# A change to a kernel

A Trainium2 kernel in raw Bass. Each change is traced through the code before it is run; then its result is given, and at the end why.

## The inputs

From the reference program:

~~~python
kernel_name = 'mk_xattn_seq_d1_seqx_r4_cb2d96'
~~~

The reference program's inputs, by name, type and shape:

~~~text
x: float32 [16, 512, 256]
ctx_1024: float32 [16, 1601, 256]
L0_xattn_Wq: float32 [256, 256]
L0_xattn_bq: float32 [256]
L0_xattn_Wk: float32 [256, 256]
L0_xattn_bk: float32 [256]
L0_xattn_Wv: float32 [256, 256]
L0_xattn_bv: float32 [256]
L0_xattn_Wo: float32 [256, 256]
L0_xattn_bo: float32 [256]
L0_xattn_W1: float32 [256, 1024]
L0_xattn_b1: float32 [1024]
L0_xattn_W2: float32 [1024, 256]
L0_xattn_b2: float32 [256]
L0_xattn_ln_q_g: float32 [256]
L0_xattn_ln_q_b: float32 [256]
L0_xattn_ln_ff_g: float32 [256]
L0_xattn_ln_ff_b: float32 [256]
~~~

## The kernel

This version passes the check below. Parts that the changes do not touch are left out, as marked.

~~~python
from contextlib import ExitStack
import concourse.bass as bass
from concourse import mybir
F32 = mybir.dt.float32
BF16 = mybir.dt.bfloat16
I32 = mybir.dt.int32
ACT = mybir.ActivationFunctionType
ALU = mybir.AluOpType
AX = mybir.AxisListType
P = 128
B, LQ, D = 16, 512, 256
LK = 1601
H, DH = 16, 16
FF = 1024
EPS = 1e-5
KC = D // P
FM = FF // P
KT = (LK + P - 1) // P
LAST = LK - (KT - 1) * P
CHUNK = 512
NCH = (LK + CHUNK - 1) // CHUNK
QT = LQ // P
HH = H // 2
UNITS = KT * 2
PARTS = 3
K_ROWS = (0, 0, 0, 1, 1, 2)
Q_ROWS = (0, 1, 2, 0, 1, 0)
STACK = 16 * len(K_ROWS)
ROWS = STACK + PARTS
VH = DH + 1
VW = VH * HH
QH = LQ // 2
# ... lines 33 to 35 left out
N_LOADS = 3 + 3 + 2 + 16
def keys_in(t):
    return P if t < KT - 1 else LAST
def width(c):
    return min(CHUNK, LK - c * CHUNK)
# ... lines 41 to 61 stand in the diff
FIRST = tuple(in_order(p, TURN) for p in PREPARE)
BOTH = tuple(in_order(p, f, TURN) for p, f in zip(PREPARE, FINISH))
LAST_BATCH = (BOTH[0],) + tuple(in_order(f, TURN) for f in FINISH[1:3]) + (FINISH[3],)
PER_BATCH = sum(map(len, BOTH))
PROLOGUE = ([(0, "ctx", (c, kc)) for c in range(NCH) for kc in range(KC)] + [(0, "k", 0), (0, "k", 1)]
            + [(0, "v", 0), (0, "k", 2), (0, "v", 1), (0, "k", 3), (0, "v", 2), (0, "x", 0), (0, "x", 1), (0, "q", 0), (0, "v", 3)]
            + [(1, "k", c) for c in range(NCH)] + [(1, "q", 0)])
BESIDE_MAXIMA = NCH + 1
# ... lines 70 to 81 stand in the diff
    return [step[2:] for step in steps].index((kind, arg))
def products(kind, arg):
# ... lines 84 to 95 stand in the diff
    return found
M_ROWS = QT * 4
TAIL = width(NCH - 1)
M_STEPS = [step for r in range(M_ROWS) for step in [(r, c) for c in range(NCH - 1)] + [(r, None)] * (r % 4 == 3)]
PER_TILE = len(M_STEPS) // KT
assert PER_TILE * KT == len(M_STEPS) and len(M_STEPS) % 2 == 0
M_END = 20
OWN = M_END // 2 * PER_TILE
EARLY = len(M_STEPS) - OWN
# ... lines 105 to 109 left out
def maxima(b, q, slot):
    ahead, m = (1, EARLY + slot) if slot < OWN else (2, slot - OWN)
    if isinstance(b, int) and b == B - 1 and q + ahead >= 4:
        return None
    return b + (q + ahead) // 4, (q + ahead) % 4, m
COST = {"scores": 512, "pv": 2048, "v": 512, "ctx": 256, "x": 256, "h": 256, "turn": 128, "k": 2048, "q": 2048,
        "wo": 1024, "w1": 1024, "w2": 1024}
def plan(steps, opening=False):
    units, slot = [], -EARLY if opening else 0
    for t in range(KT):
        per_tile = PER_TILE + AHEAD * (opening and t < EARLY // AHEAD)
        work = []
        for u in (2 * t, 2 * t + 1):
            work += [(u, "scores", j) for j in range(2)]
            work += [(u, "side", product) for product in products_at(steps, u)]
            work += [(u, "pv", None)] * (u % 2)
        costs = [COST[what[1] if kind == "side" else kind] for _, kind, what in work]
        done, placed, tile = 0, 0, {2 * t: [], 2 * t + 1: []}
        for (u, kind, what), cost in zip(work, costs):
# ... lines 129 to 133 left out
        units += [tile[2 * t], tile[2 * t + 1]]
    return units
# ... lines 136 to 138 left out
class Tally:
    def __init__(self, sem):
        self.sem, self.start, self.here, self.loop = sem, 0, 0, None
    def inc(self, ins):
        self.here += 1
        ins.then_inc(self.sem, 1)
# ... lines 145 to 157 left out
def xattn_kernel(nc, x, ctx, wq, bq, wk, bk, wv, bv, wo, bo, w1, b1, w2, b2, gq, cq, gf, cf, out):
    with ExitStack() as stack:
        def sb(name, shape, dt=F32):
            return stack.enter_context(nc.sbuf_tensor(name, shape, dt))
        def sem(name):
            return stack.enter_context(nc.semaphore(name))
        ident = sb("ident", [P, P])
        wq_sb = sb("wq_sb", [P, KC, D])
        wk_sb = sb("wk_sb", [P, KC, D])
        wv_sb = sb("wv_sb", [P, KC, D])
        wo_sb = sb("wo_sb", [P, 2, D])
        w1_sb = sb("w1_sb", [P, KC, FF])
        w2_sb = sb("w2_sb", [P, FM, D])
        bq_c = sb("bq_c", [P, KC])
        bk_c = sb("bk_c", [P, KC])
        bv_col = sb("bv_col", [P, 2])
        b1_c = sb("b1_c", [P, FM])
        half_b1 = sb("half_b1", [P, FM])
        gq_c, cq_c, gf_c, cf_c = (sb(n, [P, KC]) for n in ("gq_c", "cq_c", "gf_c", "cf_c"))
        bo_row = sb("bo_row", [P, D])
        b2_row = sb("b2_row", [P, D])
        ctx_nat = sb("ctx_nat", [P, 2, 4, D])
        ctxT = sb("ctxT", [P, KC, LK])
        x_nat = sb("x_nat", [P, QT, D])
        qnT = sb("qnT", [P, KC, LQ])
        whole = sb("whole", [P, 2, CHUNK])
        rest = sb("rest", [P, CHUNK])
# ... lines 185 to 189 left out
        chunk_max = sb("chunk_max", [P, M_ROWS, NCH])
        neg_max = sb("neg_max", [P, QT, 4])
        neg_parts = sb("neg_parts", [P, QT, PARTS, 4], BF16)
# ... lines 193 to 199 left out
        stats = sb("stats", [P, QT, 6])
        moments = sb("moments", [P, QT, 2])
        rstd, half_var, newton = (sb(n, [P, QT]) for n in ("rstd", "half_var", "newton"))
        resid = [sb(f"resid{i}", [P, 2, D]) for i in range(2)]
        h_nat = sb("h_nat", [P, 2, D])
        hT = sb("hT", [P, KC, QH])
        tanh_sb = sb("tanh_sb", [P, 2 * QH])
        ffT = sb("ffT", [P, FM, QH])
        scores = stack.enter_context(nc.psum_tensor("scores", [P, 4 * LQ], F32))
        o_ps = stack.enter_context(nc.psum_tensor("o_ps", [P, LQ], F32))
# ... lines 210 to 216 stand in the diff
        late_h = probs[:, 0, 4 * QH:6 * QH].rearrange("p (t d) -> p t d", d=D)
        hT_of, ffT_of, h_of = [hT, late_hT], [ffT, late_ff], [h_nat, late_h]
        def late_bank(step):
            return late_banks[LATE_ACT.index(step) % LATE_RING] if step in LATE_ACT else late_sums[LATE_DVE.index(step)]
# ... lines 221 to 236 left out
        side_read = sem("side_read")
        late_ready = sem("late_ready")
        late_read = sem("late_read")
        late_added = sem("late_added")
        split = sem("split")
        pool_seq = sem("pool_seq")
# ... lines 243 to 256 left out
        h_ready = sem("h_ready")
        mlp_biased = sem("mlp_biased")
        silu_done = sem("silu_done")
# ... lines 260 to 269 left out
        def per_quarter(n, b, q, more):
            return b * (4 * n) + (n * q + more)
# ... lines 272 to 289 left out
        def _(sp):
            def column(dst, src, n, landed):
                with nc.allow_non_contiguous_dma(reason="a bias, once"):
                    sp.dma_start(dst[:, 0:n], src.rearrange("(c p) -> p c", p=P)).then_inc(landed, 16)
            def load_ctx(b, c):
                if b == 0 and c >= 2:
                    dst = ffT[:, 4 * (c - 2):4 * (c - 2) + 4, :]
# ... lines 297 to 299 left out
                    else:
                        sp.dma_start(dst[0:LAST, 0, :], ctx[b, CHUNK * c:LK, :]).then_inc(ctx_beside[c - 2], 16)
# ... lines 302 to 304 left out
                else:
                    sp.dma_start(ctx_nat[0:LAST, c % 2, 0, :], ctx[b, CHUNK * c:LK, :]).then_inc(ctx_landed[c % 2], 16)
# ... lines 307 to 312 left out
            def repeat(b, g):
                wait_apart(sp, placed[g], (b + 1) * (16 * PLACED))
                heads = slice(4 * (g % 2), 4 * (g % 2) + 4)
                for dst, rows in ((k_stack[g // 2], K_ROWS), (q_stack[g // 2], Q_ROWS)):
                    for slot, part in enumerate(rows):
                        first = rows.index(part)
                        if slot != first:
                            sp.dma_start(dst[16 * slot:16 * slot + 16, heads, :],
                                         dst[16 * first:16 * first + 16, heads, :]).then_inc(stack_landed[g], 16)
            def fill_stacks(b, s):
                wait_apart(sp, scores_ready, per_quarter(UNITS, b, 2 * s - 2, 0))
# ... lines 324 to 331 left out
            def place_shift(q, start, k):
                wait_apart(sp, side_read, step_value(start, k))
# ... lines 334 to 338 left out
            def store_y(b, hf, start, k):
                if start is None:
                    sp.wait_ge(late_added, k)
                else:
                    sp.wait_ge(side_read, step_value(start, k))
                sp.dma_start(out[b, QH * hf:QH * (hf + 1), :].rearrange("(t p) d -> p t d", p=P), resid[hf][:, :, :])\
                    .then_inc(y_stored[hf], 16)
            def prologue():
# ... lines 347 to 353 left out
                for dst, src, n in ((bk_c, bk, KC), (bq_c, bq, KC), (gq_c, gq, KC), (cq_c, cq, KC)):
                    column(dst, src, n, loaded_first)
                sp.dma_start(wv_sb[:, :, :], wv.rearrange("(c p) n -> p c n", p=P)).then_inc(loaded, 16)
                for dst, src in ((bo_row, bo), (b2_row, b2)):
                    sp.dma_start(dst[:, :], src.partition_broadcast(P)).then_inc(loaded, 16)
                for e in range(2):
                    for j in range(4):
                        first = 32 * j + 16 * e
                        rows = wo.rearrange("(g e j d) n -> e j d g n", g=2, e=2, j=4)[e, j]
                        sp.dma_start(wo_sb[first:first + 16, :, :], rows).then_inc(loaded, 16)
                        with nc.allow_non_contiguous_dma(reason="a bias, once"):
                            sp.dma_start(bv_col[first:first + 16, :],
                                         bv.rearrange("(g e j d) -> e j d g", g=2, e=2, j=4)[e, j]).then_inc(loaded, 16)
                for dst, src in ((w1_sb, w1), (w2_sb, w2)):
                    sp.dma_start(dst[:, :, :], src.rearrange("(c p) n -> p c n", p=P)).then_inc(loaded, 16)
                for dst, src, n in ((b1_c, b1, FM), (gf_c, gf, KC), (cf_c, cf, KC)):
                    column(dst, src, n, loaded)
                sp.wait_ge(split, NCH)
# ... lines 372 to 377 left out
            def quarter(b, q, start, steps):
                last = isinstance(b, int) and b == B - 1
                kinds = [step[2:] for step in steps]
# ... lines 381 to 384 left out
                if q == 1 and not last:
                    load_ctx(b + 1, 0)
                    load_ctx(b + 1, 1)
                    load_x(b + 1)
                    for c in (2, 3):
                        wait_apart(sp, side_ready, step_value(start, kinds.index(("ctx", (c - 2, KC - 1)))))
                        load_ctx(b + 1, c)
# ... lines 392 to 409 stand in the diff
        @block.gpsimd
        def _(pool):
            seq = Tally(pool_seq)
            def read_parts(b, s, start, k, use):
                n, w = 5 * s + use, width(use) if use < NCH else LQ
                parts, off = (k_parts, CHUNK * use) if use < NCH else (q_parts, 0)
                src, first, second = whole[:, n % 2, 0:w], parts[:, 0, off:off + w], parts[:, 1, off:off + w]
                pool.wait_ge(side_read, step_value(start, k))
                wait(pool, split, b * 10 + n)
                seq.inc(nc.gpsimd.tensor_tensor(rest[:, 0:w], src, first, ALU.subtract))
                seq.inc(nc.gpsimd.tensor_tensor(second, src, first, ALU.subtract))
                pool.wait_ge(pool_seq, seq.value)
                nc.gpsimd.tensor_tensor(parts[:, 2, off:off + w], rest[:, 0:w], second, ALU.subtract).then_inc(split, 1)
            def follow(ins):
                seq.inc(ins)
                wait_apart(pool, pool_seq, seq.value)
            def normalise(src, dst, tiles, ready, first=0):
                y, v, t = (m[:, first:first + tiles] for m in (rstd, half_var, newton))
                for _ in range(3):
                    follow(nc.gpsimd.tensor_tensor(t, y, y, ALU.mult))
                    follow(nc.gpsimd.tensor_tensor(t, t, v, ALU.mult))
                    follow(nc.gpsimd.tensor_scalar(t, t, 1.5, None, ALU.add))
                    follow(nc.gpsimd.tensor_tensor(y, y, t, ALU.mult))
                for n in range(tiles):
                    last = nc.gpsimd.tensor_scalar(dst[:, n, :], src[:, n, :], moments[:, first + n, 0:1],
                                                   rstd[:, first + n:first + n + 1],
                                                   ALU.subtract, ALU.mult)
                last.then_inc(ready, 1)
            def normalise_x(b):
                pool.wait_ge(x_guessed, b + 1)
                normalise(x_nat, x_nat, QT, xn_ready)
            def normalise_sum(b, hf, late=0):
                pool.wait_ge(h_guessed, b * 2 + (hf + 1))
                normalise(resid[hf], h_of[late], 2, h_ready, 2 * late)
            def add_output_bias(b, hf):
                pool.wait_ge(resid_landed[hf], b * 16 + 16)
                nc.gpsimd.tensor_tensor(resid[hf][:, :, :], resid[hf][:, :, :],
                                        bo_row[:, :].unsqueeze(1).broadcast_to((P, 2, D)),
                                        ALU.add).then_inc(resid_ready, 1)
            def add_mlp_bias(b, hf):
                pool.wait_ge(h_ready, b * 2 + (hf + 1))
                nc.gpsimd.tensor_tensor(resid[hf][:, :, :], resid[hf][:, :, :],
                                        b2_row[:, :].unsqueeze(1).broadcast_to((P, 2, D)),
                                        ALU.add).then_inc(mlp_biased, 1)
            def scale_group(b, q):
                pool.wait_ge(inverted, per_quarter(1, b, q, 1))
                if q % 2 == 0:
                    nc.gpsimd.tensor_tensor(attT[:, q // 2, :], o_sb[:, :], denom[:, :], ALU.mult).then_inc(att_ready, 1)
                else:
# ... lines 459 to 468 stand in the diff
                pool.affine_select(out=ident[:, :], in_=ident[:, :], compare_op=ALU.not_equal, fill=1.0, base=0,
                                   pattern=[[-1, P]], channel_multiplier=1).then_inc(ident_made, 1)
                pool.wait_ge(ident_made, 2)
                pool.tensor_copy(ident_bf[:, :], ident[:, :]).then_inc(ident_made, 1)
# ... lines 473 to 475 left out
                for n, (s, kind, arg) in enumerate(PROLOGUE):
                    if (s, kind) == (0, "q") or s == 1:
                        read_parts(0, s, (0, 0), n, arg if kind == "k" else NCH)
                pool.wait_ge(bo_made, 1)
# ... lines 480 to 488 stand in the diff
                    scale_group(b - 1, 3)
                if ("wo", 0) in kinds:
                    for hf in range(2):
                        add_output_bias(b - 1, hf)
                    for hf in range(2):
                        normalise_sum(b - 1, hf)
                        add_mlp_bias(b - 1, hf)
# ... lines 496 to 502 stand in the diff
                scale_group(B - 1, 3)
                for hf in range(2):
                    normalise_sum(B - 1, hf, hf)
                    add_mlp_bias(B - 1, hf)
            walk(pool, prologue, quarter, epilogue, [(seq, POOL_SEQ_PER_BATCH)])
        @block.scalar
        def _(act):
            def halves_step(src, kind, arg, ff, tanh, h):
                if kind == "h":
                    for kc in range(KC):
                        last = nc.scalar.activation(h[:, kc, :], src[:, QH * kc:QH * (kc + 1)], ACT.Identity,
                                                    bias=cf_c[:, kc:kc + 1], scale=gf_c[:, kc:kc + 1])
                    return last
                for half in range(2):
                    m = 2 * arg[1] + half
                    cols = slice(QH * half, QH * (half + 1))
                    nc.scalar.activation(ff[:, m, :], src[:, cols], ACT.Identity, bias=half_b1[:, m:m + 1], scale=0.5)
                    last = nc.scalar.activation(tanh[:, cols], src[:, cols], ACT.Tanh, bias=half_b1[:, m:m + 1], scale=0.5)
                return last
            def late_step(n, kind, arg):
                act.wait_ge(late_ready, LATE.index((kind, arg)) + 1)
                hf = arg if kind == "h" else arg[0]
                turn = 0 if kind == "h" else (4 * arg[0] + arg[1])
                if turn > 1:
                    act.wait_ge(silu_done, (B - 1) * 8 + turn - 1)
                halves_step(late_bank((kind, arg)), kind, arg, ffT_of[hf], late_tanh if turn % 2 else tanh_sb, hT_of[hf])\
                    .then_inc(late_read, 1)
            def side_step(b, s, start, k, kind, arg):
                if kind in ("wo", "w2"):
                    return
                act.wait_ge(side_ready, step_value(start, k))
                if kind == "ctx":
                    c, kc = arg
                    last = nc.scalar.copy(ctxT[:, kc, CHUNK * c:CHUNK * c + width(c)], side[:, 0:width(c)])
                elif kind == "turn":
                    last = nc.scalar.copy(shift_parts[:, :], side[0:4 * PARTS, :])
                elif kind == "x":
                    last = nc.scalar.activation(qnT[:, arg, :], side[:, :], ACT.Identity, bias=cq_c[:, arg:arg + 1],
                                                scale=gq_c[:, arg:arg + 1])
                elif kind == "h":
                    last = halves_step(side, kind, arg, ffT, tanh_sb, hT)
                elif kind == "v":
                    if arg == 0:
                        wait(act, pv_done, per_quarter(KT, b, 2 * s - 2, 0))
                    tiles, rows = tiles_in(arg), keys_in(tiles_in(arg)[-1])
                    dst = v_sb[s][0:rows, tiles[0]:tiles[-1] + 1, 0:VH * HH].rearrange("p t (h e) -> p t h e", e=VH)
                    last = nc.scalar.copy(dst[:, :, :, 0:DH], side[0:rows, 0:P * len(tiles)].rearrange(
                        "p (t h e) -> p t h e", t=len(tiles), e=DH))
                elif kind in ("k", "q"):
                    use = arg if kind == "k" else NCH
                    n, w = 5 * s + use, width(use) if use < NCH else LQ
                    parts, off = (k_parts, CHUNK * use) if kind == "k" else (q_parts, 0)
                    bias, scale = (bk_c[:, s:s + 1], 1.0) if kind == "k" else (bq_c[:, s:s + 1], 1.0 / DH ** 0.5)
                    if kind == "k" and arg == 0:
                        for g in (2 - 2 * s, 3 - 2 * s):
                            wait(act, placed[g], (b + s) * (16 * PLACED))
                    wait(act, split, b * 10 + (n - 1))
                    nc.scalar.activation(whole[:, n % 2, 0:w], side[:, 0:w], ACT.Identity, bias=bias, scale=scale)
                    last = nc.scalar.activation(parts[:, 0, off:off + w], side[:, 0:w], ACT.Identity, bias=bias,
                                                scale=scale)
                else:
                    hf, m2 = arg
                    if m2 > 0:
                        act.wait_ge(silu_done, b * 8 + (4 * hf + m2))
                    last = halves_step(side, kind, arg, ffT, tanh_sb, hT)
                last.then_inc(side_read, 1)
            def copy_group(b, q):
                act.wait_ge(pv_done, per_quarter(KT, b, q, KT))
                wait(act, att_ready, per_quarter(1, b, q, 0))
                nc.scalar.copy(o_sb[:, :], o_ps[:, :]).then_inc(o_copied, 1)
            def prologue():
                for n, (s, kind, arg) in enumerate(PROLOGUE):
# ... lines 575 to 583 left out
                        act.wait_ge(setup_done, 2)
                    side_step(0, s, (0, 0), n, kind, arg)
                    if (s, kind) == (0, "q"):
                        act.wait_ge(split, NCH + 1)
                        place(act, q_stack[0], q_parts, Q_ROWS, 0)
# ... lines 589 to 595 stand in the diff
                    if u == 2:
                        if q > 0:
                            copy_group(b, q - 1)
                        elif not (isinstance(b, int) and b == 0):
                            copy_group(b - 1, 3)
                    act.wait_ge(scores_ready, per_quarter(UNITS, b, q, u + 1))
                    if pair == 0:
                        wait(act, pv_done, per_quarter(KT, b, q, t - 1))
                    nc.scalar.activation(probs[0:rows, (q + t) % 2, 2 * LQ * pair:2 * LQ * (pair + 1)],
# ... lines 605 to 614 stand in the diff
                    late_step(n, kind, arg)
            walk(act, prologue, quarter, epilogue)
        @block.vector
        def _(dve):
            seq = Tally(dve_seq)
            def link(ins):
                seq.inc(ins)
                dve.wait_ge(dve_seq, seq.value)
            def take_moments(src, tiles, stage, guessed, free, first=0):
                y, v = (m[:, first:first + tiles] for m in (rstd, half_var))
                if stage == 0:
                    for n in range(tiles):
                        seq.inc(nc.vector.bn_stats(stats[:, first + n, :], src[:, n, :]))
                elif stage == 1:
# ... lines 629 to 631 left out
                    for n in range(tiles):
                        seq.inc(nc.vector.bn_aggr(moments[:, first + n, :], stats[:, first + n, :]))
                else:
                    dve.wait_ge(dve_seq, seq.value)
                    link(nc.vector.tensor_scalar(v, moments[:, first:first + tiles, 1], EPS, None, ALU.add))
# ... lines 637 to 658 stand in the diff
                    take_moments(resid[hf], 2, stage, h_guessed, [] if hf else [(h_ready, (B - 1) * 2)], 2 * hf)
            def late_silu(hf, m2):
                dve.wait_ge(late_read, LATE_ACT.index(("w1", (hf, m2))) + 1)
                z = ffT_of[hf][:, 2 * m2:2 * m2 + 2, :]
                t = (late_tanh if m2 % 2 else tanh_sb[:, :]).rearrange("p (m q) -> p m q", q=QH)
                nc.vector.scalar_tensor_tensor(z, t, 1.0, z, ALU.add, ALU.mult).then_inc(silu_done, 1)
            def sum_moments(b, start, k, hf, stage):
                if stage == 0:
                    dve.wait_ge(side_read, step_value(start, k))
                free = [(h_ready, b * 2 + hf)] if hf else [(xn_ready, b + 2)]
                take_moments(resid[hf], 2, stage, h_guessed, free)
            def finish_silu(b, start, k, arg):
                hf, m2 = arg
                dve.wait_ge(side_read, step_value(start, k))
                z = ffT[:, 2 * m2:2 * m2 + 2, :].rearrange("p m q -> p (m q)")
                nc.vector.scalar_tensor_tensor(z, tanh_sb[:, :], 1.0, z, ALU.add, ALU.mult).then_inc(silu_done, 1)
            def x_moments(b, stage):
# ... lines 676 to 679 left out
                take_moments(x_nat, QT, stage, x_guessed, free)
            def split_keys(c):
                w, off = width(c), CHUNK * c
                src, parts = whole[:, c % 2, 0:w], [k_parts[:, part, off:off + w] for part in range(PARTS)]
                dve.wait_ge(side_read, PROLOGUE.index((0, "k", c)) + 1)
# ... lines 685 to 689 left out
            def invert_denominators(b, q, stage):
                blocks = denom[:, :].rearrange("p (c r) -> p c r", r=32)
                if stage == 0:
                    dve.wait_ge(o_copied, per_quarter(1, b, q, 1))
                    seq.inc(nc.vector.transpose(denom[:, :], o_sb[:, :]))
                else:
                    dve.wait_ge(dve_seq, seq.value)
                    link(nc.vector.reciprocal(inverse[:, :, 1], blocks[:, :, DH - q % 2]))
                    first = 1 - q % 2
                    nc.vector.transpose(denom[:, :].rearrange("p (c e r) -> p c e r", e=2, r=DH),
                                        inverse[:, :, first:first + 2].unsqueeze(3).broadcast_to((P, LQ // 32, 2, DH)))\
                        .then_inc(inverted, 1)
            def read_rows(b, q, m):
                r, c = M_STEPS[m]
                dve.wait_ge(rows_ready, per_quarter(len(M_STEPS), b, q, m + 1))
                if c is None:
                    dst = chunk_max[:, r - 3:r + 1, NCH - 1]
                    src = rows_ps[:, m % 2, 0:4 * TAIL].rearrange("p (r k) -> p r k", k=TAIL)
                else:
                    dst, src = chunk_max[:, r, c:c + 1], rows_ps[:, m % 2, :]
                nc.vector.tensor_reduce(dst, src, AX.X, ALU.max).then_inc(rows_read, 1)
            def negate_maxima(b, q):
                dve.wait_ge(rows_read, per_quarter(len(M_STEPS), b, q, len(M_STEPS)))
# ... lines 713 to 720 left out
            def prologue():
# ... lines 722 to 724 left out
                for s in range(2):
                    nc.vector.memset(k_stack[s][STACK:ROWS, :, :], 1.0).then_inc(stack_ones, 1)
                    if s == 0:
                        for c in range(NCH):
# ... lines 729 to 737 left out
                nc.vector.tensor_tensor(bo_row[:, :], o_ps[:, 0:D], bo_row[:, :], ALU.add).then_inc(bo_made, 1)
# ... lines 739 to 741 left out
            def quarter(b, q, start, steps):
                first, last = (isinstance(b, int) and b == n for n in (0, B - 1))
                bm, qm = (b, q + 1) if q < 3 else (b + 1, 0)
                for u, work in enumerate(plan(steps, b == q == 0)):
# ... lines 746 to 748 left out
                    if u in (2, 3) and not (first and q == 0):
                        invert_denominators(*((b, q - 1) if q > 0 else (b - 1, 3)), u - 2)
                    if q == 1 and not last and X_UNIT <= u < X_UNIT + STAGES:
                        x_moments(b + 1, u - X_UNIT)
                    for k, kind, arg in at(steps, u - 1):
                        if kind == "w1":
                            finish_silu(b - 1, start, k, arg)
                    for k, (_, end, kind, arg) in enumerate(steps):
                        if kind == "wo" and end < u < end + STAGES:
# ... lines 758 to 760 left out
                    if u == M_END - 1 and not (last and q == 3):
                        negate_maxima(bm, qm)
                    for k, kind, arg in at(steps, u):
                        if kind in ("wo", "w2"):
                            add_step(b - 1, start, k, kind, arg)
                        if kind == "wo":
                            sum_moments(b - 1, start, k, arg, 0)
            def epilogue(start):
                for stage in range(2):
                    invert_denominators(B - 1, 3, stage)
                for hf in range(2):
                    late_sum("wo", hf)
                    late_moments(hf)
# ... lines 774 to 781 stand in the diff
            side_bank = side
# ... lines 783 to 792 stand in the diff
                            pe.wait_ge(late_read, LATE_ACT.index(("h", hf)) + 1)
                    if kind == "ctx":
                        if b == 0 and arg[0] >= 2:
                            pe.wait_ge(ctx_beside[arg[0] - 2], 16)
                        else:
                            pe.wait_ge(ctx_landed[arg[0] % 2], 16 if b == 0 else b * 32 - 16 + 16 * (arg[0] // 2 + 1))
                    elif kind == "turn":
                        pe.wait_ge(max_negated, b)
                    elif kind == "x":
                        pe.wait_ge(xn_ready, b + 1)
                    elif kind == "wo":
                        pe.wait_ge(att_ready, b * 4 + 4)
# ... lines 805 to 811 stand in the diff
                    place_of = ffT[:, 4 * (c - 2):4 * (c - 2) + 4, :] if b == 0 and c >= 2 else ctx_nat[:, c % 2, :, :]
                    ins = nc.tensor.transpose(side[:, P * t:P * t + rows], place_of[0:rows, t, P * j:P * (j + 1)],
                                              ident[0:rows, 0:rows])
                elif kind == "turn":
                    ins = nc.tensor.matmul(side[0:4 * PARTS, P * i:P * (i + 1)],
                                           neg_parts[:, i, :, :].rearrange("p a h -> p (a h)"), ident_bf[:, :],
                                           start=True, stop=True)
                elif kind == "x":
                    ins = nc.tensor.transpose(side[:, P * i:P * (i + 1)], x_nat[:, i, P * arg:P * (arg + 1)], ident[:, :])
                elif kind == "k":
                    ins = nc.tensor.matmul(side[:, 0:width(arg)], wk_sb[:, j, P * s:P * (s + 1)],
                                           ctxT[:, j, CHUNK * arg:CHUNK * arg + width(arg)],
                                           start=(j == 0), stop=(j == KC - 1))
                elif kind == "q":
                    ins = nc.tensor.matmul(side[:, :], wq_sb[:, j, P * s:P * (s + 1)], qnT[:, j, :],
                                           start=(j == 0), stop=(j == KC - 1))
                elif kind == "v":
                    rows, t = keys_in(i), i - 4 * arg
                    ins = nc.tensor.matmul(side[0:rows, P * t:P * (t + 1)], ctxT[:, j, P * i:P * i + rows],
                                           wv_sb[:, j, P * s:P * (s + 1)], start=(j == 0), stop=(j == KC - 1))
                elif kind == "wo":
                    q0 = QH * arg + P * i
                    ins = nc.tensor.matmul(side[:, D * i:D * (i + 1)], attT[:, j, q0:q0 + P], wo_sb[:, j, :],
                                           start=(j == 0), stop=(j == 1))
                elif kind == "h":
                    ins = nc.tensor.transpose(side[:, QH * i + P * j:QH * i + P * (j + 1)], h_of[hf][:, j, P * i:P * (i + 1)],
                                              ident[:, :])
                elif kind == "w1":
                    m = 2 * arg[1] + i
# ... lines 841 to 847 stand in the diff
            def side_step(b, s, start, k, kind, arg):
                todo = products(kind, arg)
                for n, product in enumerate(todo):
                    side_product(b, s, start, k, kind, arg, product, n, n == len(todo) - 1)
            def make_rows(b, q, m):
# ... lines 853 to 857 left out
                wait(pe, rows_read, per_quarter(len(M_STEPS), b, q, m - 1))
                for row in [r] if c is not None else range(r - 3, r + 1):
                    t, h = row // 4, 4 * (q % 2) + row % 4
                    k0, w, d0 = (CHUNK * c, CHUNK, 0) if c is not None else (CHUNK * (NCH - 1), TAIL, TAIL * (row - r + 3))
                    last = nc.tensor.matmul(rows_ps[:, m % 2, d0:d0 + w], q_stack[s][0:STACK, h, P * t:P * (t + 1)],
                                            k_stack[s][0:STACK, h, k0:k0 + w], start=True, stop=True)
                last.then_inc(rows_ready, 1)
            def make_scores(b, q, u, n):
                t, s = u // 2, q // 2
                if n == 0:
                    if u == 0:
                        pe.wait_ge(shift_landed, per_quarter(16 * PARTS, b, q, 16 * PARTS))
                    wait(pe, exp_done, per_quarter(UNITS, b, q, u - 1))
                j = 2 * (u % 2) + n
                h = 4 * (q % 2) + j
                ins = nc.tensor.matmul(scores[0:keys_in(t), LQ * j:LQ * (j + 1)],
                                       k_stack[s][:, h, P * t:P * t + keys_in(t)], q_stack[s][:, h, :],
                                       start=True, stop=True)
                if n == 1:
                    ins.then_inc(scores_ready, 1)
            def multiply_v(b, q, t):
                pe.wait_ge(exp_done, per_quarter(UNITS, b, q, 2 * t + 2))
                if t == 0:
                    wait(pe, o_copied, per_quarter(1, b, q, 0))
# ... lines 882 to 884 left out
                for j in range(4):
                    col = VH * (4 * (q % 2) + j) - DH * (q % 2)
                    last = nc.tensor.matmul(o_ps[32 * j:32 * j + 32, :], v_sb[q // 2][0:rows, t, col:col + 32],
                                            probs[0:rows, (q + t) % 2, LQ * j:LQ * (j + 1)],
                                            start=(t == 0), stop=(t == KT - 1))
                last.then_inc(pv_done, 1)
            def prologue():
                pe.wait_ge(ident_made, 3)
                m, beside = 0, len(PROLOGUE) - BESIDE_MAXIMA
                for n, (s, kind, arg) in enumerate(PROLOGUE):
# ... lines 895 to 898 left out
                    if n == beside:
                        pe.wait_ge(bv_spread, 3)
                        for g in range(2):
                            last = nc.tensor.matmul(o_ps[:, 0:D], probs[:, 0, P * g:P * (g + 1)], wo_sb[:, g, :],
                                                    start=(g == 0), stop=(g == 1))
                        last.then_inc(bo_product, 1)
# ... lines 905 to 908 left out
                    side_step(0, s, (0, 0), n, kind, arg)
                for m in range(m, len(M_STEPS)):
                    make_rows(0, 0, m)
                side_step(1, None, (0, BEFORE - 1), 0, "turn", 0)
                pe.wait_ge(stack_ones, 2)
# ... lines 914 to 920 stand in the diff
                            make_scores(b, q, u, arg)
                        elif what == "max":
# ... lines 923 to 935 stand in the diff
                            multiply_v(b, q - 1, KT - 1)
                        elif not (isinstance(b, int) and b == 0):
                            multiply_v(b - 1, 3, KT - 1)
            def epilogue(start):
                multiply_v(B - 1, 3, KT - 1)
                pe.wait_ge(rows_read, B * 4 * len(M_STEPS))
                pe.wait_ge(side_read, step_value(start, -1))
                for kind, arg in LATE:
                    todo = products(kind, arg)
                    for n, product in enumerate(todo):
                        side_product(B - 1, None, None, None, kind, arg, product, n, n == len(todo) - 1, late=True)
# ... lines 947 to 950 left out
def kernel(**inputs):
# ... lines 952 to 960 left out
    args.append(nc.dram_tensor("out", (B, LQ, D), F32, kind="ExternalOutput").ap())
    xattn_kernel(nc, *args)
    return run_bass_kernel_spmd(nc, [arrays], core_ids=[0]).results[0]["out"]
~~~

## The check

Each version is built for the chip and then run in the instruction-level simulator with its race detector on. The run must end, and the outputs must be finite and agree with the reference within bounds. A version can fail by a data race, a semaphore race, a deadlock, NaN or inf, wrong values, a read of memory that it has not written, or a refusal by the build. The simulator fills memory that was never written with NaN and refuses most reads of bytes that still belong to an earlier tile.

## Change 1, to the kernel above

~~~diff
--- before.py
+++ after.py
@@ -41,21 +41,22 @@
 def tiles_in(c):
     return range(4 * c, min(4 * c + 4, KT))
 PREPARE = (
-    [(0, 1, "v", 0), (2, 3, "v", 1), (4, 5, "v", 2), (11, 11, "v", 3)],
-    [(u, u, "ctx", (n // KC, n % KC)) for n, u in enumerate((0, 1, 2, 3, 5, 6, 7, 8))]
-    + [(12, 13, "k", 0), (14, 15, "k", 1), (16, 17, "k", 2), (18, 18, "k", 3), (19, 19, "x", 0), (20, 20, "x", 1),
-       (24, 24, "q", 0)],
-    [(0, 1, "v", 0), (2, 3, "v", 1), (4, 5, "v", 2), (6, 6, "v", 3)],
-    [(0, 1, "k", 0), (2, 3, "k", 1), (4, 5, "k", 2), (6, 6, "k", 3), (8, 9, "q", 0)],
+    [(0, 2, "v", (1, 0)), (3, 5, "v", (1, 1)), (9, 11, "v", (1, 2)), (12, 12, "v", (1, 3))],
+    [(u, u, "ctx", (n // KC, n % KC)) for n, u in enumerate((0, 1, 2, 3, 6, 7, 8, 9))]
+    + [(10, 11, "k", (0, 0)), (12, 13, "k", (0, 1)), (14, 15, "k", (0, 2)), (16, 16, "k", (0, 3)), (17, 17, "x", 0),
+       (18, 18, "x", 1), (19, 21, "q", 0)],
+    [(4, 6, "v", (0, 0)), (8, 9, "v", (0, 1)), (12, 14, "v", (0, 2)), (18, 18, "v", (0, 3)), (20, 21, "k", (1, 0)),
+     (23, 24, "k", (1, 1))],
+    [(0, 1, "k", (1, 2)), (2, 2, "k", (1, 3)), (5, 7, "q", 1)],
 )
-PREPARED = ((0, 1), (1, 0), (1, 0), (1, 1))
 FINISH = (
-    [(8, 9, "wo", 0), (18, 18, "h", 0), (20, 21, "wo", 1), (24, 24, "w1", (0, 0))],
-    [(10, 10, "w1", (0, 1))],
-    [(8, 8, "w1", (0, 2)), (10, 10, "w1", (0, 3)), (13, 15, "w2", 0), (17, 17, "h", 1), (18, 19, "w1", (1, 0)),
-     (20, 21, "w1", (1, 1))],
-    [(11, 12, "w1", (1, 2)), (14, 15, "w1", (1, 3)), (18, 20, "w2", 1)],
+    [(6, 8, "wo", 0), (15, 15, "h", 0), (16, 17, "wo", 1), (18, 19, "w1", (0, 0)), (20, 21, "w1", (0, 1)),
+     (23, 24, "w1", (0, 2))],
+    [(4, 5, "w1", (0, 3)), (23, 25, "w2", (0, 0))],
+    [(0, 3, "w2", (0, 1)), (7, 7, "h", 1), (10, 11, "w1", (1, 0)), (15, 17, "w1", (1, 1))],
+    [(3, 4, "w1", (1, 2)), (8, 10, "w1", (1, 3)), (12, 16, "w2", (1, 0)), (17, 21, "w2", (1, 1))],
 )
+FINISHING = ("wo", "h", "w1", "w2")
 TURN = [(22, 22, "turn", 0)]
 def in_order(*lists):
     return sorted(sum(lists, []), key=lambda step: step[:2])
@@ -70,12 +71,16 @@
 BEFORE = len(PROLOGUE) + 1
 LATER = BEFORE + sum(map(len, FIRST)) - PER_BATCH
 LATE = ([("wo", 0), ("wo", 1), ("h", 0)] + [("w1", (0, m)) for m in range(4)] + [("h", 1)]
-        + [("w1", (1, m)) for m in range(4)] + [("w2", 0), ("w2", 1)])
+        + [("w1", (1, m)) for m in range(4)] + [("w2", (hf, i)) for hf in range(2) for i in range(2)])
 LATE_ACT = [step for step in LATE if step[0] in ("h", "w1")]
 LATE_DVE = [step for step in LATE if step[0] in ("wo", "w2")]
 LATE_RING = 3
 def starts(first, quarters):
     return [first + sum(map(len, quarters[:q])) for q in range(4)]
+def half_of(kind, arg):
+    return arg if kind in ("k", "v") else (arg, 0) if kind == "q" else (None, arg)
+def batch_of(b, kind, arg):
+    return b - 1 if kind in FINISHING else b if kind == "v" and arg[0] == 1 else b + 1
 def at(steps, u):
     return [(n, kind, arg) for n, (_, last, kind, arg) in enumerate(steps) if last == u]
 def index(steps, kind, arg):
@@ -84,12 +89,12 @@
     if kind in ("v", "ctx"):
         c = arg if kind == "v" else arg[0]
         return [(t, kc) for t in tiles_in(c) for kc in (range(KC) if kind == "v" else [arg[1]])]
-    first, second = {"turn": (QT, 1), "x": (QT, 1), "k": (1, KC), "q": (1, KC), "wo": (2, 2), "h": (KC, 2), "w1": (2, KC), "w2": (2, FM)}[kind]
+    first, second = {"turn": (QT, 1), "x": (QT, 1), "k": (1, KC), "q": (1, KC), "wo": (2, 2), "h": (KC, 2), "w1": (2, KC), "w2": (1, FM)}[kind]
     return [(i, j) for i in range(first) for j in range(second)]
 def products_at(steps, u):
     found = []
     for n, (first, last, kind, arg) in enumerate(steps):
-        todo, units = products(kind, arg), last - first + 1
+        todo, units = products(kind, half_of(kind, arg)[1]), last - first + 1
         for k, product in enumerate(todo):
             if first + k * units // len(todo) == u:
                 found.append((n, kind, arg, product, k, k == len(todo) - 1))
@@ -210,7 +215,8 @@
         side = stack.enter_context(nc.psum_tensor("side", [P, CHUNK], F32))
         rows_ps = stack.enter_context(nc.psum_tensor("rows_ps", [P, 2, CHUNK], F32))
         late_banks = [scores[:, CHUNK * 2:CHUNK * 3], scores[:, CHUNK * 3:CHUNK * 4], side[:, :]]
-        late_sums = [scores[:, 0:CHUNK], scores[:, CHUNK:CHUNK * 2], rows_ps[:, 0, :], rows_ps[:, 1, :]]
+        late_sums = [scores[:, 0:CHUNK], scores[:, CHUNK:CHUNK * 2], rows_ps[:, 0, :], rows_ps[:, 1, :], o_ps[:, :],
+                     scores[:, 0:CHUNK]]
         late_ff = probs[:, 1, :].rearrange("p (m q) -> p m q", q=QH)
         late_tanh = probs[:, 0, 0:2 * QH]
         late_hT = probs[:, 0, 2 * QH:4 * QH].rearrange("p (c q) -> p c q", q=QH)
@@ -392,18 +398,18 @@
                 if q == 2:
                     if not last:
                         fill_stacks(b + 1, 0)
-                    if ("w2", 0) in kinds:
-                        store_y(b - 1, 0, start, kinds.index(("w2", 0)))
+                    if ("w2", (0, 1)) in kinds:
+                        store_y(b - 1, 0, start, kinds.index(("w2", (0, 1))))
                 if q == 3:
                     load_resid(b, 0)
-                    if ("w2", 1) in kinds:
-                        store_y(b - 1, 1, start, kinds.index(("w2", 1)))
+                    if ("w2", (1, 1)) in kinds:
+                        store_y(b - 1, 1, start, kinds.index(("w2", (1, 1))))
                 if ("turn", 0) in kinds:
                     place_shift((q + 1) % 4, start, kinds.index(("turn", 0)))
             def epilogue(start):
                 load_resid(B - 1, 1)
                 for hf in range(2):
-                    store_y(B - 1, hf, None, LATE_DVE.index(("w2", hf)) + 1)
+                    store_y(B - 1, hf, None, LATE_DVE.index(("w2", (hf, 1))) + 1)
                 for hf in range(2):
                     sp.wait_ge(y_stored[hf], 16 * B)
             walk(sp, prologue, quarter, epilogue)
@@ -459,10 +465,11 @@
                     follow(nc.gpsimd.tensor_tensor(o_sb[:, :], o_sb[:, :], denom[:, :], ALU.mult))
                     nc.gpsimd.tensor_tensor(attT[:, q // 2, :], attT[:, q // 2, :], o_sb[:, :], ALU.add)\
                         .then_inc(att_ready, 1)
-            def splits(b, s, start, steps):
+            def splits(b, start, steps):
                 for k, (_, _, kind, arg) in enumerate(steps):
                     if kind in ("k", "q"):
-                        read_parts(b, s, start, k, arg if kind == "k" else NCH)
+                        s, c = half_of(kind, arg)
+                        read_parts(b, s, start, k, c if kind == "k" else NCH)
             def prologue():
                 pool.memset(ident[:, :], 0.0).then_inc(ident_made, 1)
                 pool.wait_ge(ident_made, 1)
@@ -480,9 +487,8 @@
                 pool.wait_ge(loaded, 16 * N_LOADS)
             def quarter(b, q, start, steps):
                 kinds = [step[2:] for step in steps]
-                ahead, s = PREPARED[q]
                 if q == 3:
-                    splits(b + ahead, s, start, steps)
+                    splits(b + 1, start, steps)
                 if q > 0:
                     scale_group(b, q - 1)
                 elif not (isinstance(b, int) and b == 0):
@@ -496,7 +502,7 @@
                 if ("x", 0) in kinds:
                     normalise_x(b + 1)
                 if q != 3:
-                    splits(b + ahead, s, start, steps)
+                    splits(b + 1, start, steps)
             def epilogue(start):
                 for hf in range(2):
                     add_output_bias(B - 1, hf)
@@ -589,7 +595,6 @@
                 n = len(PROLOGUE)
                 side_step(0, 0, (0, n), 0, "turn", 0)
             def quarter(b, q, start, steps):
-                ahead, s = PREPARED[q]
                 for u in range(UNITS):
                     t, pair = u // 2, u % 2
                     rows = keys_in(t)
@@ -605,10 +610,8 @@
                                          scores[0:rows, 2 * LQ * pair:2 * LQ * (pair + 1)], ACT.Exp)\
                         .then_inc(exp_done, 1)
                     for k, kind, arg in at(steps, u):
-                        if kind in ("h", "w1"):
-                            side_step(b - 1, None, start, k, kind, arg)
-                        else:
-                            side_step(b + ahead, s, start, k, kind, arg)
+                        s, c = half_of(kind, arg)
+                        side_step(batch_of(b, kind, arg), s, start, k, kind, c)
             def epilogue(start):
                 copy_group(B - 1, 3)
                 for n, (kind, arg) in enumerate(LATE_ACT):
@@ -637,22 +640,28 @@
                     link(nc.vector.tensor_scalar(y.bitcast(I32), v.bitcast(I32), -0.5, float(0x5F3759DF),
                                                  ALU.mult, ALU.add))
                     nc.vector.tensor_scalar(v, v, -0.5, None, ALU.mult).then_inc(guessed, 1)
-            def add_step(b, start, k, kind, hf):
+            def add_sum(kind, arg, sums):
+                if kind == "wo":
+                    dst, sums = resid[arg][:, :, :], sums[:, :].rearrange("p (t d) -> p t d", d=D)
+                else:
+                    dst, sums = resid[arg[0]][:, arg[1], :], sums[:, 0:D]
+                return nc.vector.tensor_tensor(dst, sums, dst, ALU.add)
+            def add_step(b, start, k, kind, arg):
+                hf = arg if kind == "wo" else arg[0]
                 dve.wait_ge(side_ready, step_value(start, k))
                 if kind == "wo":
                     dve.wait_ge(resid_ready, b * 2 + (hf + 1))
                 else:
                     dve.wait_ge(mlp_biased, b * 2 + (hf + 1))
-                nc.vector.tensor_tensor(resid[hf][:, :, :], side[:, :].rearrange("p (t d) -> p t d", d=D),
-                                        resid[hf][:, :, :], ALU.add).then_inc(side_read, 1)
-            def late_sum(kind, hf):
-                dve.wait_ge(late_ready, LATE.index((kind, hf)) + 1)
+                add_sum(kind, arg, side).then_inc(side_read, 1)
+            def late_sum(kind, arg):
+                hf = arg if kind == "wo" else arg[0]
+                dve.wait_ge(late_ready, LATE.index((kind, arg)) + 1)
                 if kind == "wo":
                     dve.wait_ge(resid_ready, (B - 1) * 2 + (hf + 1))
                 else:
                     dve.wait_ge(mlp_biased, (B - 1) * 2 + (hf + 1))
-                nc.vector.tensor_tensor(resid[hf][:, :, :], late_bank((kind, hf)).rearrange("p (t d) -> p t d", d=D),
-                                        resid[hf][:, :, :], ALU.add).then_inc(late_added, 1)
+                add_sum(kind, arg, late_bank((kind, arg))).then_inc(late_added, 1)
             def late_moments(hf):
                 dve.wait_ge(late_added, LATE_DVE.index(("wo", hf)) + 1)
                 for stage in range(STAGES):
@@ -774,8 +783,8 @@
                 for kind, arg in LATE_ACT:
                     if kind == "w1":
                         late_silu(*arg)
-                for hf in range(2):
-                    late_sum("w2", hf)
+                for kind, arg in LATE_DVE[2:]:
+                    late_sum(kind, arg)
             walk(dve, prologue, quarter, epilogue, [(seq, DVE_SEQ_PER_BATCH)])
         @block.tensor
         def _(pe):
@@ -783,10 +792,12 @@
             def side_product(b, s, start, k, kind, arg, product, n, last, late=False):
                 i, j = product
                 side = late_bank((kind, arg)) if late else side_bank
-                hf = 0 if not late else arg[0] if kind == "w1" else arg
+                hf = 0 if not late else arg[0] if kind in ("w1", "w2") else arg
                 if n == 0:
                     if not late:
                         wait(pe, side_read, step_value(start, k - 1))
+                    elif (kind, arg) == LATE_DVE[-1]:
+                        pe.wait_ge(late_added, 1)
                     elif (kind, arg) in LATE_ACT:
                         wait(pe, late_read, LATE_ACT.index((kind, arg)) + 1 - LATE_RING)
                         if kind == "w1":
@@ -805,7 +816,7 @@
                     elif kind == "h":
                         pe.wait_ge(h_ready, b * 2 + (arg + 1))
                     elif kind == "w2":
-                        pe.wait_ge(silu_done, b * 8 + 4 * (arg + 1))
+                        pe.wait_ge(silu_done, b * 8 + 4 * (arg[0] + 1))
                 if kind == "ctx":
                     c, rows = arg[0], keys_in(i)
                     t = i - 4 * c
@@ -841,7 +852,8 @@
                     ins = nc.tensor.matmul(side[:, QH * i:QH * (i + 1)], w1_sb[:, j, P * m:P * (m + 1)], hT_of[hf][:, j, :],
                                            start=(j == 0), stop=(j == KC - 1))
                 else:
-                    ins = nc.tensor.matmul(side[:, D * i:D * (i + 1)], ffT_of[hf][:, j, P * i:P * (i + 1)], w2_sb[:, j, :],
+                    t = arg[1]
+                    ins = nc.tensor.matmul(side[:, 0:D], ffT_of[hf][:, j, P * t:P * (t + 1)], w2_sb[:, j, :],
                                            start=(j == 0), stop=(j == FM - 1))
                 if last:
                     ins.then_inc(late_ready if late else side_ready, 1)
@@ -914,7 +926,6 @@
                 pe.wait_ge(ones_set, 2)
             def quarter(b, q, start, steps):
                 bm, qm = (b, q + 1) if q < 3 else (b + 1, 0)
-                ahead, s = PREPARED[q]
                 for u, work in enumerate(plan(steps, b == q == 0)):
                     for what, arg in work:
                         if what == "scores":
@@ -923,13 +934,10 @@
                             if maxima(b, q, arg):
                                 make_rows(*maxima(b, q, arg))
                         elif what == "side":
-                            kind = arg[1]
-                            if kind == "turn":
-                                side_product(per_quarter(1, bm, qm, 1), None, start, *arg)
-                            elif kind in ("wo", "h", "w1", "w2"):
-                                side_product(b - 1, None, start, *arg)
-                            else:
-                                side_product(b + ahead, s, start, *arg)
+                            k, kind, which, product, n, last = arg
+                            half, c = half_of(kind, which)
+                            b_of = per_quarter(1, bm, qm, 1) if kind == "turn" else batch_of(b, kind, which)
+                            side_product(b_of, half, start, k, kind, c, product, n, last)
                         elif u > 1:
                             multiply_v(b, q, u // 2 - 1)
                         elif q > 0:
~~~

### Trace

1. Hunks, in order.
 - PREPARE/FINISH: new units for v, ctx, k, x, q, wo, h, w1 and w2. Args of v/k become (half, chunk), q becomes the half. k(1,0) and k(1,1) move to quarter 2. w2 is split per 128-row tile. PREPARED goes.
 - LATE: four w2 steps. half_of and batch_of are new.
 - products: w2 is (1, FM). products_at uses the stripped arg.
 - late_sums: six entries, with o_ps and scores bank 0 again.
 - SP: store_y keyed on ("w2",(hf,1)).
 - Pool: splits(b+1) derives the half from each step.
 - ACT: side_step arguments come from half_of/batch_of.
 - DVE: add_sum, add_step and late_sum write one resid tile for w2.
 - PE: late wait on late_added, w2 silu wait on arg[0], w2 output side[:, 0:D], dispatch via batch_of.

2. Do merged steps overlap in the single `side` bank? UNITS = 26.
 - Quarter 0: v 0-2, v 3-5, wo0 6-8, v 9-11, v 12, h0 15, wo1 16-17, w1 18-19, w1 20-21, turn 22, w1 23-24.
 - Quarter 1: ctx 0..3, w1 4-5, ctx 6..9, k 10-11, 12-13, 14-15, 16, x 17, x 18, q 19-21, turn 22, w2 23-25.
 - Quarter 2: w2 0-3, v 4-6, h1 7, v 8-9, w1 10-11, v 12-14, w1 15-17, v 18, k 20-21, turn 22, k 23-24.
 - Quarter 3: k 0-1, k 2, w1 3-4, q 5-7, w1 8-10, w2 12-16, w2 17-21, turn 22.
 None overlap. Each first product still does `wait(pe, side_read, step_value(start, k - 1))`, so the bank has one owner at a time.

3. Does every product fall inside its span? `first + k * units // len(todo)`: w2 has 8 products. Over 3 units the last is 7*3//8 = 2, over 4 it is 3, over 5 it is 4. v chunk 0 has 8 over 3, last 2. Chunk 3 has only tile 12, 2 products in one unit. q has 2 over 3 units, at 19 and 20, with its reader at 21, which is late but not early. Every step's reader comes no earlier than its last product.

4. Are args and batches right? v(1,c) gives batch b, formerly ahead 0. v(0,c), k, q, x and ctx give b+1, formerly ahead 1. Finishing steps give b-1. half_of("q",1) is (1,0), so ACT and PE see s=1, and Pool passes NCH. ctx, x, h, wo and w1 keep their arg with half None. LAST_BATCH takes BOTH[0], which holds v(1,*) for batch 15, still needed by its quarters 2 and 3.

5. ctxT lifetime: ctx in quarter 1 overwrites what v(1,*) read in quarter 0. ACT waits side_ready for the ctx transposes, issued after v(1,3). The Trainium skill says matmuls start and complete in program order, so those reads are finished. k(1,*) and v(0,*) follow in quarters 2 and 3, before the next ctx.

6. v_sb: v(1,0) is copied at unit 2 after `pv_done` reaches 4*13*b. The last of those comes from multiply_v(b-1,3,12) at unit 1, ahead of unit 2. v(0,0) for b+1 needs pv_done 52b+26. Its last part is at quarter 2 unit 1, before unit 4. Neither overwrites nor deadlocks.

7. k(1,0) in quarter 2: can it overwrite k_parts still being placed, or hang? ACT does `wait(act, placed[g], (b + s) * (16 * PLACED))` for g = 0, 1 with b+1 and s=1, so batch b+1's half-0 placement must have landed. SP issues `fill_stacks(b + 1, 0)` first among the printed quarter 2 work. It waits for scores through quarter 1, while the splits of half 0 are in Pool's quarter 1 list. Nothing printed there depends on quarter 2 unit 21. The body of fill_stacks is left out. The data hazard is closed by the placed wait and the printed dependencies are acyclic.

8. whole and split: for batch b+1, n runs 0..4 in quarter 1, 5 and 6 in quarter 2, 7..9 in quarter 3. n=6 waits split at 10(b+1)+5, meaning entries 0..4 are read, including n=4 in the same slot. Pool takes 5 and 6 at the end of quarter 2 and 7..9 at the start of quarter 3, keeping the order. Pool still makes ten read_parts per batch, so POOL_SEQ_PER_BATCH holds. scale_group(b,2) comes after q(1) at unit 7 and is needed by copy_group(b,3) in the next quarter 0, so no cycle.

9. Earlier wo0: PE at unit 6 waits att_ready 4b. Pool's scale_group(b-1,3) needs DVE units 2 and 3, which need ACT's copy at unit 2, which needs PE's pv at unit 1. All precede unit 6. h0 at 15 follows moments starting at 8. wo1 at 16 follows h0, so normalising half 1 into h_nat comes after the transposes: DVE waited on wo1's side_ready first. DVE moments of wo1 run in units 17 to 19, the last stage just ahead of negate_maxima at 19. Both use seq.value taken at emission, so the sharing of unit 19 is harmless.

10. ffT and tanh: silu for w1(0,2) ending at 24 runs at unit 25, inside the loop. w1(0,3) ends at 5 and runs at 6. w2(0,0) starts at 23 after silu_done (b-1)*8+4. w2(0,1) ends at quarter 2 unit 3, before w1(1,0) rewrites ffT at 10-11. PE order plus side_ready covers ACT's write. Half 1 w2 ends at 21 of quarter 3, before the next batch's w1.

11. resid: w2 adds side[:, 0:D], [128,256], to resid[hf][:, tile, :], same shape, one PSUM input. Both tiles wait mlp_biased. store_y waits side_read past tile 1, which is after tile 0. w2(0,0) ends at unit 25, and `at(steps, u)` reaches it. Next quarter's first PE step waits for that count.

12. Earlier x at 17: PE waits xn_ready, which needs x_moments at X_UNIT. The value of X_UNIT is in left-out lines. Nothing printed shows it at or beyond 17. x_moments and normalise_x keep their printed order, with scale_group(b,0) needing only DVE unit 3.

13. Epilogue banks: LATE_DVE maps to scores 0, scores 1, rows 0, rows 1, o_ps, scores 0. Is o_ps free for w2(1,0)? Late wo waited att_ready 4B, which follows inverted, which follows o_copied, the last o_ps read. PE issues w2 later, so it is closed. Is scores 0 free for w2(1,1)? `pe.wait_ge(late_added, 1)` is met by the wo0 add, its only reader. The separate chain still waits silu_done (B-1)*8+8. rows_ps is covered by `pe.wait_ge(rows_read, B * 4 * len(M_STEPS))`. Stores wait late_added 4 and 6, matching indexes 3 and 5 plus one.

14. Accumulation: each w2 bank sees one group, start at j=0 and stop at j=7. first_mm clears the bank's bits, and no other group is open there. PSUM allocation is unchanged, and the new slices lie inside existing tensors.

15. Weighing: no printed line yields a fault. The riskiest access is the last w2 into scores bank 0, closed by `pe.wait_ge(late_added, 1)`. Next is k(1,0) over k_parts, closed by the placed wait. The residual risk is the unseen X_UNIT and fill_stacks body. The forecast is a pass.

Verdict before the run: it passes the check (chance of passing: 86 in 100).

### Result

The version passed the check. It also gave the right result on a Trainium2 chip.

## Why change 1 passed

A near version failed with a data race:

~~~text
RaceCondition: Single-core race (core 0)
WRITE(h_nat) without proper synchronization with prior op READ(h_nat) which is PE instruction #1095, but this WRITE is only synchronized with PE instructions through #1094.
Prior Instruction I-22772 :  PE Matmult wait:S[h_ready]>=1 out=[dt.float32@side_set:[[512, 128], [1, 128]]] in=[dt.float32@ident_set:[[128, 128], [1, 128]], dt.float32@h_nat_set:[[512, 128], [1, 128]]] start_tensor_calc=True stop_tensor_calc=True is_transpose=True tile_size=(128, 128) tile_position=(0, 0) 
[cut]
~~~

From that version to this one:

~~~diff
--- before.py
+++ after.py
@@ -51,5 +51,5 @@
 )
 FINISH = (
-    [(6, 8, "wo", 0), (13, 14, "wo", 1), (16, 16, "h", 0), (17, 18, "w1", (0, 0)), (19, 21, "w1", (0, 1)),
+    [(6, 8, "wo", 0), (15, 15, "h", 0), (16, 17, "wo", 1), (18, 19, "w1", (0, 0)), (20, 21, "w1", (0, 1)),
      (23, 24, "w1", (0, 2))],
     [(4, 5, "w1", (0, 3)), (23, 25, "w2", (0, 0))],
~~~

The easiest break is the single buffer `h_nat`. PE's `("h", 0)` transposes read it, and Pool's `normalise_sum` for half 1 rewrites it. Pool waits only for `h_guessed` at `b * 2 + (hf + 1)`. Nothing printed there waits directly for PE to finish reading half 0. The order therefore has to come through what leads to `h_guessed`, here `("wo", 1)`. In this version `(15, 15, "h", 0), (16, 17, "wo", 1)` puts the transposes first. `wo` 1's last product increments `side_ready`, DVE's `add_step` waits for it, and the moments then lead to `h_guessed` and Pool. The Trainium skill's PSUM page says that matmuls start and complete in program order, so that increment covers the transposes.

The near version has `(13, 14, "wo", 1), (16, 16, "h", 0)`. There `h_guessed` for half 1 can arrive before the transposes are even issued. The message shows this: a PE transpose of `h_nat` that waits for `h_ready` at 1 is #1095, while the write is synchronised only through #1094. The writer is not named; it is likely Pool's half 1 `tensor_scalar` in `normalise`. The deciding rule comes from the code's wait chain, and the message confirms it.

The trace in hindsight. The forecast was right. Step 9 decided it: "wo1 at 16 follows h0, so normalising half 1 into h_nat comes after the transposes" is exactly the order that the near version lacks. Step 15 ranks scores bank 0 and `k_parts` as riskiest and leaves this access out, though step 9 had closed it. Step 12 rested on the unseen `X_UNIT`, step 7 partly on the unseen body of `fill_stacks`, and step 8's Pool count on the unseen `POOL_SEQ_PER_BATCH`. The pass settles these doubts for the checked run, and the chip run also gave the right result.

To carry over. When steps are reordered in a hand-written schedule, check each single buffer whose rewrite is ordered after its reader only through a later step's semaphore on the reader's engine. Here `("h", 0)` ahead of `("wo", 1)` on PE gives that order.
